# A change to a kernel

A Trainium2 kernel in raw Bass. Each change is traced through the code before it is run; then its result is given, and at the end why.

## The inputs

The reference program's inputs, by name, type and shape:

~~~text
x: float32 [2, 512, 128]
ctx_1024: float32 [2, 77, 128]
mask_BxS2_ik0: int32 [2, 77]
L0_xattn_Wq: float32 [128, 128]
L0_xattn_Wk: float32 [128, 128]
L0_xattn_Wv: float32 [128, 128]
L0_xattn_Wo: float32 [128, 128]
L0_ffn_ln1_w: float32 [128]
L0_ffn_ln1_b: float32 [128]
L0_ffn_q_w: float32 [128, 128]
L0_ffn_q_b: float32 [128]
L0_ffn_k_w: float32 [128, 128]
L0_ffn_k_b: float32 [128]
L0_ffn_v_w: float32 [128, 128]
L0_ffn_v_b: float32 [128]
L0_ffn_o_w: float32 [128, 128]
L0_ffn_o_b: float32 [128]
L0_ffn_ln2_w: float32 [128]
L0_ffn_ln2_b: float32 [128]
L0_ffn_router_w: float32 [128, 16]
L0_ffn_fc1_w: float32 [16, 128, 512]
L0_ffn_fc1_b: float32 [16, 512]
L0_ffn_fc2_w: float32 [16, 512, 128]
L0_ffn_fc2_b: float32 [16, 128]
L1_xattn_Wq: float32 [128, 512]
L1_xattn_Wk: float32 [128, 512]
L1_xattn_Wv: float32 [128, 512]
L1_xattn_Wo: float32 [512, 128]
L1_xattn_bo: float32 [128]
L1_ffn_Wqkv: float32 [384, 128]
L1_ffn_bqkv: float32 [384]
L1_ffn_Wo: float32 [128, 128]
L1_ffn_bo: float32 [128]
L1_ffn_g1: float32 [128]
L1_ffn_be1: float32 [128]
L1_ffn_g2: float32 [128]
L1_ffn_be2: float32 [128]
L1_ffn_Wg: float32 [8, 128]
L1_ffn_W1: float32 [8, 128, 512]
L1_ffn_b1: float32 [8, 512]
L1_ffn_W2: float32 [8, 512, 128]
L1_ffn_b2: float32 [8, 128]
L2_xattn_Wq: float32 [1024, 128]
L2_xattn_Wk: float32 [1024, 128]
L2_xattn_Wv: float32 [1024, 128]
L2_xattn_Wu: float32 [128, 1024]
L2_xattn_bu: float32 [128]
L2_xattn_qn_w: float32 [64]
L2_xattn_qn_b: float32 [64]
L2_xattn_kn_w: float32 [64]
L2_xattn_kn_b: float32 [64]
L2_ffn_norm1_w: float32 [128]
L2_ffn_norm2_w: float32 [128]
L2_ffn_wq: float32 [128, 128]
L2_ffn_wk: float32 [128, 128]
L2_ffn_wv: float32 [128, 128]
L2_ffn_wo: float32 [128, 128]
L2_ffn_router_w: float32 [128, 8]
L2_ffn_sh_gate: float32 [128, 256]
L2_ffn_sh_up: float32 [128, 256]
L2_ffn_sh_down: float32 [256, 128]
L2_ffn_e_gate: float32 [8, 128, 256]
L2_ffn_e_up: float32 [8, 128, 256]
L2_ffn_e_down: float32 [8, 256, 128]
L3_xattn_Wq: float32 [1024, 128]
L3_xattn_Wk: float32 [1024, 128]
L3_xattn_Wv: float32 [1024, 128]
L3_xattn_Wo: float32 [128, 1024]
L3_xattn_bo: float32 [128]
L3_ffn_gate_v: float32 [8, 128]
L3_ffn_gate_g: float32 [8]
L3_ffn_gate_b: float32 [8]
L3_ffn_w1_v: float32 [8, 512, 128]
L3_ffn_w1_g: float32 [8, 512]
L3_ffn_b1: float32 [8, 512]
L3_ffn_w2_v: float32 [8, 128, 512]
L3_ffn_w2_g: float32 [8, 128]
L3_ffn_b2: float32 [8, 128]
~~~

## The kernel

This version passes the check below. Parts that the changes do not touch are left out, as marked.

~~~python
from contextlib import ExitStack
import numpy as np
import concourse.bass as bass
from concourse import mybir
ALU = mybir.AluOpType
ACT = mybir.ActivationFunctionType
F32 = mybir.dt.float32
BF16 = mybir.dt.bfloat16
I32 = mybir.dt.int32
AX_X = mybir.AxisListType.X
P = 128
B = 2
S = 512
TB = S // P
NT = B * TB
KV = 77
# ... lines 17 to 22 left out
HALF, CHUNKS = 8 * KV, 5
CHUNKED = CHUNKS * P
XATTN = [
    dict(G=1, H=16, dh=8, mask=True, qk_norm=False, bias=False),
    dict(G=4, H=8, dh=64, mask=False, qk_norm=False, bias=True),
    dict(G=8, H=16, dh=64, mask=False, qk_norm=True, bias=True),
    dict(G=8, H=16, dh=64, mask=False, qk_norm=False, bias=True),
]
MOE = [
    dict(E=16, C=4, act=ACT.Gelu, W=1028),
    dict(E=8, C=4, act=ACT.Relu, W=1028),
    dict(E=8, C=2, act=ACT.Silu, W=768),
    dict(E=8, C=4, act=ACT.Silu, W=1028),
]
CAPACITY = 2 * -(-B * S // 16)
# ... lines 38 to 43 stand in the diff
    p = np.arange(P)
    f = np.float32
    return {
        "ident": np.eye(P, dtype=f),
        "headmask": (p[:, None] // DS == np.arange(HS)).astype(f),
        "halfmask": (p[:, None] // 64 == np.arange(2)).astype(f),
        "later": np.triu(np.ones((P, P), f), 1) * f(-1e30),
        "before": np.triu(np.ones((P, P), f)),
        "firstness": np.broadcast_to(16.0 - np.arange(16, dtype=f), (P, 16)),
        "neghalf": np.full((P, 16), -0.5, f),
        "ones": np.ones((P, P), f),
        "nought": np.zeros((P, CHUNKED - HALF), f),
        "places": np.broadcast_to(np.arange(1, P + 1, dtype=f), (P, P)),
        "queue": np.broadcast_to(np.arange(E0, dtype=f) * CAPACITY - 1, (P, E0)),
    }
def queue_constants():
    e = np.arange(8)
    wide = lambda v: np.broadcast_to(np.asarray(v, np.float32).reshape(1, -1), (P, np.size(v)))
    return {
# ... lines 63 to 69 stand in the diff
    row = lambda v: np.broadcast_to(v.reshape(1, -1), (P, v.size))
    blocks = dict(constants())
    blocks["ctxT"] = inp["ctx_1024"].transpose(2, 0, 1).reshape(P, B * KV)
    for l in range(4):
        n = f"L{l}_xattn_"
        out = inp[n + ("Wu" if l == 2 else "Wo")]
        if l >= 2:
            wq, wk, wv, out = inp[n + "Wq"].T, inp[n + "Wk"].T, inp[n + "Wv"].T, out.T
# ... lines 78 to 80 left out
        in_rows = lambda v: v.reshape(G, P, P).transpose(1, 0, 2).reshape(P, G * P)
        blocks[f"x{l}_wk"], blocks[f"x{l}_wv"] = wk, wv
        blocks[f"x{l}_wq"] = wq if l == 2 else in_rows(wq.T)
        blocks[f"x{l}_wo"] = in_rows(out)
        if l:
            blocks[f"x{l}_bo"] = row(inp[n + ("bu" if l == 2 else "bo")])
# ... lines 87 to 118 left out
    return blocks
def expert_layout(inp):
    up = lambda w: w
    down = lambda w: w.reshape(w.shape[0], -1, P, P).transpose(0, 2, 1, 3).reshape(w.shape[0], P, -1)
    bias = lambda v: v.reshape(v.shape[0], 4, P).transpose(0, 2, 1)
    out = []
    out.append(np.concatenate([up(inp["L0_ffn_fc1_w"]), down(inp["L0_ffn_fc2_w"]), bias(inp["L0_ffn_fc1_b"])], 2))
    out.append(np.concatenate([up(inp["L1_ffn_W1"]), down(inp["L1_ffn_W2"]), bias(inp["L1_ffn_b1"])], 2))
    m = "L2_ffn_"
    routed = np.concatenate([inp[m + "e_gate"], inp[m + "e_up"], down(inp[m + "e_down"])], 2)
    shared = np.concatenate([inp[m + "sh_gate"][None], inp[m + "sh_up"][None], down(inp[m + "sh_down"][None])], 2)
    out.append(np.concatenate([routed, shared]))
    m = "L3_ffn_"
    out.append(np.concatenate([inp[m + "w1_v"].transpose(0, 2, 1), down(inp[m + "w2_v"].transpose(0, 2, 1)), bias(inp[m + "b1"])], 2))
    return out
def cuts(at):
    return [at[n][0] + at[n][2] for n in ("x0_wo", "m0_b2", "m1_b2", "m2_router", "m3_b2")]
# ... lines 136 to 142 stand in the diff
            return ctx.enter_context(nc.sbuf_tensor(name, shape, dt))
        def sem(name):
            return ctx.enter_context(nc.semaphore(name))
        def sems(names):
            return [sem(n) for n in names.split()]
        ends = cuts(at)
        held = sb("held", [P, ends[-1]])
        def w(name, lo=0, hi=None):
            a, r, c = at[name]
            return held[0:r, a + lo:a + (c if hi is None else hi)]
        x_res = sb("x_res", [P, NT * P])
        r_res = sb("r_res", [P, NT * P])
        xT_all = sb("xT_all", [P, NT * P])
        keys_of_tokens = sb("keys_of_tokens", [P, B * 16 * KV])
        values_out_all = sb("values_out_all", [P, B * 2 * CHUNKED])
        wexp = sb("wexp", [P, 2, 1028])
        mask_i = sb("mask_i", [P, B, 4 * KV], I32)
        stats = sb("stats", [P, NT, 6])
        mv = sb("mv", [P, NT, 2])
        var = sb("var", [P, 4, 16])
        rstd = sb("rstd", [P, 4, 16])
        small = sb("small", [P, 4, 64])
        arena = sb("arena", [P, ARENA])
# ... lines 166 to 172 stand in the diff
        act_pad = sb("act_pad", [P, 4])
        psum = ctx.enter_context(nc.psum_tensor("psum", [P, 8 * BANK], F32))
        def bank(n, lo, hi, rows=P):
            return psum[0:rows, n * BANK + lo:n * BANK + hi]
        def take(sizes):
            views, a = {}, 0
            for name, n in sizes.items():
                views[name] = arena[:, a:a + n]
                a += n
            assert a <= ARENA, a
            return views
        def two(v):
            return v.rearrange("p (j n) -> p j n", j=2)
        X = take(dict(qT=8192, E=4 * CHUNKED, PT=3 * CHUNKED, sq=2048, xn=NT * P))
        X2 = take(dict(qT=8192, qn=4096, qsq=4096, kn=2048, gap=768, E=4 * CHUNKED, PT=3 * CHUNKED))
# ... lines 188 to 212 left out
        k_rest, q_rest, xT_self = spare[:, 1536:2048], values_out_all[:, 0:S], values_out_all[:, S:2 * S]
        xn_self = U["xn"]
        ctxT_all = xT_all[:, :]
        H = take(dict(qkv=NT * 384, prod=4 * S, sc=128, cc=NT * P))
        M = take(dict(h=2 * 2048, s=2048, w2n=1024, s2=8 * P, diag=8 * P, gv=P, gwT=8, ga=P, gb=P, gc=P,
                      m12=256, pre=256, tot=16, mk=256, gT=NT * P, gates=NT * 16))
# ... lines 219 to 221 left out
        rows3 = arena[:, 0:8192].rearrange("p (e n) -> p e n", e=8)
        s1_all, s2_col = n_sum[:, 0:32], n_sum[:, 32:40]
        hT, sg, w2n = two(M["h"]), two(M["s"]), two(M["w2n"])
        D = take(dict(past_M=12032, w=2 * 1028, xin=4 * P, xe=2 * P, h=2 * 512, y=4 * P, back=16 * P, loc=256, slot=64))
# ... lines 226 to 231 stand in the diff
        x_stat, x_rstd, x_xn, x_xTp, x_xT = sems("x_stat x_rstd x_xn x_xTp x_xT")
        kn_ps, kn_ok, kT_ps, k_ps, v_ps, k_own, v_own = sems("kn_ps kn_ok kT_ps k_ps v_ps k_own v_own")
        ksq_ok, kvar_ok, krstd_ok = sems("ksq_ok kvar_ok krstd_ok")
        q_nat, centred = sems("q_nat centred")
# ... lines 236 to 249 left out
        m_stat, m_rstd, m_xn, m_xTp, m_xT, lg_ps, lg_ok = sems("m_stat m_rstd m_xn m_xTp m_xT lg_ps lg_ok")
        g_sub, g_exp, g_m, g_loc, gate_ok, gT_ps, gT_ok, b2_ps, b2_ok = sems(
# ... lines 252 to 257 left out
        d_stored = [sem(f"d_stored{n}") for n in range(4)]
        d_back = [sem(f"d_back{n}") for n in range(4)]
        slots_ok, d_hot = sems("slots_ok d_hot")
        d_T, d_xe, d_H, d_h, d_O, d_y, d_done = sems("d_T d_xe d_H d_h d_O d_y d_done")
        f_stat, f_rstd, f_done = sems("f_stat f_rstd f_done")
        cleared, tiles_ok, sent = sems("cleared tiles_ok sent")
        q_in = [sem(f"q_in{n}") for n in range(4)]
# ... lines 265 to 276 left out
            def then(self, instruction):
                self.n += 1
                instruction.then_inc(self.sem, 1)
                at = self.base + self.n
                self.eng.wait_ge(self.sem, at if self.i is None else self.i * self.per + at)
        AFTER0, HELD0, STORED0, BACK0 = E0, 2 + E0, 16 * (1 + E0 // 4), 16 * 4
# ... lines 283 to 287 left out
        WB = [[0, 0], [0, 0], [0, 0], [5, 4]]
# ... lines 289 to 462 left out
        def _(sp):
# ... lines 464 to 466 left out
            for n, end in enumerate(ends):
                sp.dma_start(held[:, first:end], packed[:, first:end]).then_inc(in_held[n], 16)
                first = end
                if n == 0:
                    sp.dma_start(mask_i[:, :, :], mask).then_inc(in_mask, 16)
# ... lines 472 to 475 left out
            def load0(e, side):
                src = experts[0].rearrange("e p n -> p e n")[:, bass.ds(e, 1), :]
                sp.dma_start(W0[side].unsqueeze(1), src).then_inc(w0_in[side], 16)
            def store_answer(e, side):
                sp.wait_ge(d_y, e + 3)
                dst = answers.rearrange("(e p) d -> p e d", p=P)[:, bass.ds(e, 1), :]
                sp.dma_start(dst, D["y"][:, side * P:(side + 1) * P].unsqueeze(1)).then_inc(d_stored[side], 16)
            def load_ahead(e, side):
                sp.wait_ge(d_O, e + 1)
                load0(e + 4, side)
            def store_split(u, b):
                q_rows = parts_q[u, b].rearrange("(p n) t -> p n t", n=3)
                first = 2 * (B * u + b) + 1
                for n, (k_ready, k_at, q_ready, q_at) in enumerate(((hi_ok, first, hi_ok, first + 1),
# ... lines 490 to 492 left out
                    sp.dma_start(parts_k[u, b, n].rearrange("(p n) t -> p n t", n=3),
                                 k_parts[:, n, :].unsqueeze(1).broadcast_to([P, 3, S])).then_inc(part_out[b], 16)
                    sp.wait_ge(q_ready, q_at)
                    sp.dma_start(q_rows[:, n, :], q_parts[:, n, :]).then_inc(part_out[b], 16)
            def load_group(u, x):
# ... lines 498 to 500 left out
                for n in range(3):
                    rows = slice(24 * n, 24 * n + 24)
# ... lines 503 to 530 left out
                                load(2, side, side)
            selfattn(0)
            sp.wait_ge(uo_ps, 4 * 2 * GROUPS)
            for side in range(2, 4):
# ... lines 535 to 541 stand in the diff
                    store_answer(i * 4 + k, k)
            for k in range(4):
                store_answer(E0 - 4 + k, k)
            def queues1():
                def weights(j):
# ... lines 547 to 568 stand in the diff
                sp.wait_ge(ye_ps, 2 + KB[l])
                if l == 2:
                    selfattn(1)
                else:
# ... lines 573 to 586 left out
        def _(pool):
# ... lines 588 to 630 left out
            def xattn(l):
                L = XATTN[l]
                all_tokens(x_stat, l + 1, x_rstd)
                if L["bias"]:
                    pool.wait_ge(x_xn, B * (l + 1))
                    x3 = x_res[:, :].rearrange("p (t d) -> p t d", d=P)
                    pool.tensor_tensor(x3, x3, w(f"x{l}_bo").unsqueeze(1).broadcast_to([P, NT, P]), ALU.add).then_inc(bias_ok, 1)
# ... lines 638 to 658 left out
            def selfattn(u):
# ... lines 660 to 662 left out
                for x in range(GROUPS):
# ... lines 664 to 672 left out
                    step.then(pool.tensor_tensor(top_rest, top_rest, parts[:, :, :, 1], ALU.subtract))
# ... lines 674 to 682 left out
            def queues():
                pool.wait_ge(slots_ok, 1)
                for side in range(4):
                    pool.wait_ge(d_stored[side], 16 * (1 + E0 // 4))
                for g, n in returns():
                    pool.indirect_dma_start(
                        D["back"][:, n * P:(n + 1) * P], None, answers,
# ... lines 690 to 706 stand in the diff
                gv = small[0:8, 0, 33:34]
                step.then(pool.tensor_tensor(gv, gv, half[0:8, 0:1], ALU.pow))
                pool.tensor_tensor(gv, gv, w("m3_gate_g"), ALU.mult).then_inc(n_pow, 1)
            def row_norms3():
# ... lines 711 to 714 left out
            def experts3():
                pool.wait_ge(n_s2, 2)
                with pool.Fori(0, 4) as i:
                    for side in range(2):
                        pool.wait_ge(w_in[side], i * 16 + 16 * (WB[3][side] + 1))
                        carry(5 + side)
                        pool.tensor_copy(s1_now[:, side, :], s1_all[:, bass.ds(i * 8 + side * 4, 4)])
# ... lines 722 to 746 left out
        def _(act):
# ... lines 748 to 791 left out
            def xattn(l):
# ... lines 793 to 822 left out
                for n in range(HALVES[l] + TURN):
                    at = FIRST_HALF[l] + n
                    if n < HALVES[l]:
                        act.wait_ge(e_sub, at + 1)
                        e = E4[l][:, n % 4, 0:HALF]
                        act.activation(e, e, ACT.Exp, scale=1.0 if L["mask"] else dh ** -0.5).then_inc(e_exp, 1)
# ... lines 829 to 841 left out
            def self_tokens(u, b, n):
# ... lines 843 to 845 left out
                else:
                    act.wait_ge(ut_ps, t_count(u, "own", "tokens"))
# ... lines 848 to 852 left out
            def self_projected(u, b, which, n):
                parts, rest, own = ((k_parts, k_rest, "s0_k_b"), (q_parts, q_rest, "s0_q_b"))[which]
                func, kw = (ACT.Identity, dict(bias=w(own))) if u == 0 else (ACT.Copy, {})
                if b == 0:
                    act.wait_ge(pj_ps, 3 * u + which + 1)
                    act.activation(parts[:, 0, :], bank(n, 0, BANK), func, **kw)
                    act.activation(rest, bank(n, 0, BANK), func, **kw).then_inc(hi_ok, 1)
                else:
                    act.wait_ge(ut_ps, t_count(u, "own", "kq"[which]))
# ... lines 862 to 864 left out
            def selfattn(u):
# ... lines 866 to 886 left out
                def tokens_out(b):
                    act.wait_ge(ut_ps, t_count(u, "tokens", b))
# ... lines 889 to 917 left out
            def moe_input(l):
                held_in(act, [1, 2, 3, 4][l])
                for b in range(B):
                    act.wait_ge(m_xTp, (l - 1) + b + 1)
                    act.activation(xT_all[:, b * S:(b + 1) * S], bank(XT[l] + b, 0, BANK), ACT.Copy).then_inc(m_xT, 1)
# ... lines 923 to 950 left out
            def experts(l):
# ... lines 952 to 988 left out
            def experts1():
                turned_gates(1)
                for j in range(TILES1):
                    act.wait_ge(w0_in[j % 4], 16 * (E0 // 4 + j // 4 + 1))
                    if j >= 2:
                        act.wait_ge(d_O, AFTER0 + j - 1)
                    act.wait_ge(d_H, AFTER0 + j + 1)
# ... lines 996 to 1000 left out
            def norms3():
                held_in(act, 4)
                block_done(act, 7)
                act.activation(M["gv"][0:8, :], w("m3_gate_v"), ACT.Square, accum_out=small[0:8, 0, 32:33]).then_inc(n_gv, 1)
# ... lines 1005 to 1046 left out
        def _(dve):
# ... lines 1048 to 1052 left out
            dve.sem_inc(d_y, 2)
            for side in range(4):
                dve.sem_inc(d_stored[side], 16)
            def mask_term():
                dve.wait_ge(in_mask, 16)
                step.then(dve.tensor_copy(mask_f, mask_i[:, :, :].rearrange("p b n -> p (b n)")))
                mask = mask_f.rearrange("p (b n) -> p b n", b=B).unsqueeze(2).broadcast_to([P, B, 2, 4 * KV])
                dve.tensor_scalar(ext, mask, 1.0, MASKED, ALU.subtract, ALU.mult).then_inc(ext_ok, 1)
# ... lines 1061 to 1092 left out
            def wide(v, n=TB):
                return v.unsqueeze(1).broadcast_to([P, n, P])
# ... lines 1095 to 1098 left out
            def centre_weights():
# ... lines 1100 to 1105 left out
                dve.memset(small[:, 1, 63:64], 0.0).then_inc(centred, 1)
# ... lines 1107 to 1114 left out
            def own_keys(l):
                keys = prepared(l)[0]
                if l == 0:
                    dve.wait_ge(k_ps, 1)
                    for b in range(B):
                        dve.tensor_tensor(heads_of(keys[:, b * 2 * HALF:(b + 1) * 2 * HALF]),
                                          bank(7, b * KV, (b + 1) * KV).unsqueeze(1).broadcast_to([P, HS, KV]),
                                          w("headmask").unsqueeze(2).broadcast_to([P, HS, KV]), ALU.mult).then_inc(k_own, 1)
# ... lines 1123 to 1158 left out
            def xattn(l):
# ... lines 1160 to 1208 left out
                for n in range(HALVES[l] + ADD):
# ... lines 1210 to 1222 left out
                    if n < HALVES[l]:
                        if n >= 4:
                            dve.wait_ge(pT_ps, at - 3)
                        dve.tensor_tensor(weights_of(n), scores_of(n), wide_heads(part(n, 0)), ALU.subtract).then_inc(e_sub, 1)
# ... lines 1227 to 1277 left out
            def selfattn(u):
                l = 2 * u
                def maximum(a):
# ... lines 1281 to 1286 left out
                    dve.tensor_reduce(top[:, x % 2, qt, j:j + 2], src, AX_X, ALU.max, negate=True).then_inc(us_ok, 1)
# ... lines 1288 to 1338 left out
            def experts_input(l, src):
                dve.wait_ge(m_rstd, MOE_AT[l] + 1)
                if l == 1:
                    scaled(src, src)
                    step.then(dve.tensor_tensor(tiles(src[:, :]), tiles(src[:, :]), wide(w("h_g1"), NT), ALU.mult))
                    for b in range(B):
                        a = src[:, b * S:(b + 1) * S]
                        dve.tensor_tensor(tiles(a), tiles(a), wide(w("h_be1")), ALU.add).then_inc(m_xn, 1)
# ... lines 1347 to 1351 left out
                if l == 3:
                    dve.tensor_tensor(logits[:, 0:NT * E_].rearrange("p (t e) -> p t e", e=E_),
                                      src.rearrange("p (t e) -> p t e", e=E_),
                                      w("m3_gate_b").unsqueeze(1).broadcast_to([P, NT, E_]), ALU.add).then_inc(lg_ok, 1)
# ... lines 1356 to 1362 left out
            def two_token():
# ... lines 1364 to 1384 left out
                dve.tensor_tensor(s4, s4, top.unsqueeze(2).broadcast_to([P, 2, 2, 16]), ALU.subtract).then_inc(t1_e, 1)
# ... lines 1386 to 1389 left out
                for j in range(B):
# ... lines 1391 to 1396 left out
                    dve.tensor_tensor(H["cc"][:, j * S:(j + 1) * S], prod[:, j, 0], prod[:, j, 1], ALU.add).then_inc(t1_av, 1)
# ... lines 1398 to 1404 left out
            def norms3():
                dve.wait_ge(n_gv, 1)
                dve.tensor_scalar(small[0:8, 0, 33:34], small[0:8, 0, 32:33], 1e-24, None, ALU.max).then_inc(n_max, 1)
                dve.wait_ge(n_pow, 1)
                dve.tensor_scalar(M["gv"][0:8, :], w("m3_gate_v"), small[0:8, 0, 33:34], None, ALU.mult).then_inc(n_pow, 1)
# ... lines 1410 to 1424 left out
            def gating(l):
# ... lines 1426 to 1439 left out
                else:
# ... lines 1441 to 1444 left out
                    dve.tensor_tensor(gc, LG, bc(small[:, 0, 0:NT]), ALU.subtract).then_inc(g_sub, 1)
# ... lines 1446 to 1449 left out
                if l == 0:
                    m12 = M["m12"].rearrange("p (k t e) -> p k t e", k=2, t=NT)
                    pre = M["pre"].rearrange("p (k t e) -> p k t e", k=2, t=NT)
                    step.then(dve.memset(pre[:, :, 0, :], 0.0))
                    for t in range(1, NT):
                        step.then(dve.tensor_tensor(pre[:, :, t, :], pre[:, :, t - 1, :], m12[:, :, t - 1, :], ALU.add))
                    dve.tensor_tensor(M["tot"], pre[:, 0, NT - 1, :], m12[:, 0, NT - 1, :], ALU.add).then_inc(g_m, 1)
                    dve.wait_ge(g_loc, 1)
                    step.then(dve.scalar_tensor_tensor(M["mk"], bank(0, 0, 2 * n), float(CAPACITY), M["m12"], ALU.is_le, ALU.mult))
                    step.then(dve.tensor_tensor(D["loc"], bank(0, 0, 2 * n), M["mk"], ALU.mult))
                    step.then(dve.tensor_tensor(ranks, D["loc"][:, 0:n], D["loc"][:, n:2 * n], ALU.add))
                    return
                if l == 2:
                    step.then(dve.tensor_reduce(small[:, 0, 0:NT], gc, AX_X, ALU.max))
                    dve.tensor_tensor(gc, gc, bc(small[:, 0, 0:NT]), ALU.subtract).then_inc(g_sub, 1)
                    dve.wait_ge(g_exp, 3)
                    step.then(dve.tensor_tensor(M["ga"][:, 0:n], m1, m2, ALU.add))
                    step.then(dve.tensor_tensor(ga, ga, gc, ALU.mult))
                    step.then(dve.tensor_reduce(total, ga, AX_X, ALU.add))
                    step.then(dve.reciprocal(total, total))
                    step.then(dve.tensor_tensor(G_, ga, bc(total), ALU.mult))
# ... lines 1471 to 1476 stand in the diff
                t3 = lambda v: v[:, 0:n].rearrange("p (t e) -> p t e", e=E_)
                e8 = lambda v: v.rearrange("p (e k) -> p e k", k=8)
                square = [P, 8, 8]
                m, pre, ga = t3(M["m12"]), t3(M["pre"]), t3(M["ga"])
                tiles_of, start = small[:, 0, 32:40], small[:, 0, 40:48]
                ended = small[:, 1, 32:40]
                dve.wait_ge(lg_ok, 1)
                top_mask(m, t3(logits), 0, shape)
                step.then(dve.memset(pre[:, 0, :], 0.0))
                for t in range(1, NT):
                    step.then(dve.tensor_tensor(pre[:, t, :], pre[:, t - 1, :], m[:, t - 1, :], ALU.add))
                dve.tensor_tensor(M["tot"][:, 0:E_], pre[:, NT - 1, :], m[:, NT - 1, :], ALU.add).then_inc(g_m, 1)
                dve.tensor_copy(gates[:, :, 0:E_], m).then_inc(gate_ok, 1)
                dve.wait_ge(g_loc, 2)
                step.then(dve.tensor_tensor(e8(M["mk"][:, 0:64]), bank(0, n, n + 8).unsqueeze(2).broadcast_to(square),
                                            w("r_steps").unsqueeze(1).broadcast_to(square), ALU.is_gt))
                step.then(dve.tensor_reduce(tiles_of, e8(M["mk"][:, 0:64]), AX_X, ALU.add))
                each = tiles_of.unsqueeze(1).broadcast_to(square)
                step.then(dve.tensor_tensor(e8(M["mk"][:, 64:128]), e8(w("r_ahead")), each, ALU.mult))
                step.then(dve.tensor_reduce(start, e8(M["mk"][:, 64:128]), AX_X, ALU.add))
# ... lines 1497 to 1510 stand in the diff
                    if j >= 2:
                        dve.wait_ge(d_H, AFTER0 + j - 1)
                    dve.tensor_copy(D["xe"][:, j % 2 * P:(j % 2 + 1) * P], bank(j % 2, 0, P)).then_inc(d_xe, 1)
# ... lines 1514 to 1524 stand in the diff
                for j in range(TILES1):
                    if j + 2 < TILES1:
                        features(j + 2)
# ... lines 1528 to 1534 stand in the diff
                dve.wait_ge(b2_ps, [1, 2, 0, 3][l])
                dve.wait_ge(gate_ok, [1, 2, 0, 3][l])
                dve.tensor_tensor(acc[:, :], acc[:, :], psum[:, BB[l] * BANK:(BB[l] + 2) * BANK], ALU.add).then_inc(b2_ok, 1)
                dve.wait_ge(b2_ok, [1, 2, 0, 3][l])
            def gates0():
# ... lines 1540 to 1542 left out
                bc = lambda v: v.unsqueeze(2).broadcast_to(shape)
                ga = M["ga"][:, 0:n].rearrange("p (t e) -> p t e", e=E_)
                G_ = gates[:, :, 0:E_]
                total = small[:, 0, 24:32]
                q3 = lambda v: v.rearrange("p (n e) -> p n e", e=E_)
                place = D["slot"][:, 0:16]
                step.then(dve.tensor_tensor(q3(M["pre"]), q3(M["mk"]),
                                            w("queue").unsqueeze(1).broadcast_to([P, 2 * NT, E_]), ALU.mult))
                step.then(dve.tensor_tensor(M["pre"], M["pre"], D["loc"], ALU.add))
                step.then(dve.tensor_reduce(place, q3(M["pre"]), AX_X, ALU.add))
                dve.tensor_copy(slot_i[:, 0:16], place).then_inc(slots_ok, 1)
# ... lines 1554 to 1564 left out
                step.then(dve.tensor_reduce(D["slot"][:, 48:64], q3(M["mk"]), AX_X, ALU.add))
            def experts(l):
# ... lines 1567 to 1591 left out
            def experts0():
                def features(e, side, i):
                    dve.wait_ge(d_T, e + 1)
                    dve.tensor_scalar(D["xe"][:, side % 2 * P:(side % 2 + 1) * P], bank(side % 2, 0, P),
                                      w("s0_ln2_w"), w("s0_ln2_b"), ALU.mult, ALU.add).then_inc(d_xe, 1)
                def answer(e, side, i):
                    dve.wait_ge(d_O, e + 1)
                    dve.wait_ge(d_stored[side], i * 16 + 16)
                    dve.tensor_copy(D["y"][:, side * P:(side + 1) * P], bank(4 + side % 2, 0, P)).then_inc(d_y, 1)
                def selected(e, side, i):
                    if not isinstance(e, int) or e > 1:
                        dve.wait_ge(d_T, e - 1)
                    dve.tensor_tensor(chosen[side % 2].rearrange("p (t c) -> p t c", c=P),
                                      w("places").unsqueeze(1).broadcast_to([P, NT, P]),
                                      ranks.rearrange("p (t e) -> p t e", e=E0)[:, :, bass.ds(e, 1)].broadcast_to([P, NT, P]),
                                      ALU.is_equal).then_inc(d_hot, 1)
# ... lines 1608 to 1621 left out
                for g in range(2 * B):
                    dve.wait_ge(d_back[g], 16 * 4)
                    for n in [n for group, n in returns() if group == g]:
                        a = x_res[:, n % NT * P:(n % NT + 1) * P]
                        last = dve.scalar_tensor_tensor(a, D["back"][:, n * P:(n + 1) * P], D["slot"][:, 48 + n:49 + n], a,
                                                        ALU.mult, ALU.add)
# ... lines 1628 to 1632 left out
            def last_norm():
# ... lines 1634 to 1639 left out
                dve.tensor_tensor(x_res[:, :], x_res[:, :], r_res[:, :], ALU.add).then_inc(f_done, 1)
# ... lines 1641 to 1660 left out
        def _(pe):
            pe.sem_inc(ye_ps, 2)
            ident = w("ident")
            mm, turn = pe.matmul, pe.transpose
            def prep(l):
# ... lines 1666 to 1670 left out
                if l == 1:
                    pe.wait_ge(d_h, 2 + E0)
                    pe.wait_ge(d_y, 2 + E0)
                elif l == 2:
                    pe.wait_ge(d_y, HELD0 + TILES1)
# ... lines 1676 to 1696 left out
                def slot(entry):
                    n = entry - (2 if l == 2 else 3)
                    if n >= 0:
                        kind, i = kinds[n], n % len(parts)
                        first = FIRST_A[l] if kind == "a" else FIRST_W[l]
                        pe.wait_ge({"a": a_ok, "w": w_ok, "vw": vw_ok}[kind], first + i + 1)
# ... lines 1703 to 1720 left out
                for b, half in parts:
# ... lines 1722 to 1726 left out
                    mm(psum[:, first + HALF:first + CHUNKED], wo[:, 0:P], w("nought"), start=True, stop=True).then_inc(w_ps, 1)
# ... lines 1728 to 1736 left out
            def xattn(l):
# ... lines 1738 to 1783 left out
                Q = qT_all.rearrange("p (b g t) -> p b g t", b=B, g=8)
                rows = halves_of(keys_of_tokens[:, 0:len(prep_parts(l)) * HALF], l)
                VW = halves_of(values_out_all[:, 0:len(prep_parts(l)) * CHUNKED], l, CHUNKED)
                def scores(n, at):
# ... lines 1788 to 1792 left out
                    for lo, hi, g in pieces(l == 2):
                        tokens = Q[:, b, 4 * half + g, i * P:(i + 1) * P] if l == 2 else xT_all[:, t * P:(t + 1) * P]
# ... lines 1795 to 1844 left out
            def self_projected(u, b, which, n):
                if b == 0:
                    pe.wait_ge(s_xT, 3 * u + 1)
                else:
                    pe.wait_ge(ut_ok, t_count(u, "own", "tokens"))
# ... lines 1850 to 1857 left out
            def selfattn(u):
# ... lines 1859 to 1938 left out
                def turn_tokens(b):
                    t_free("tokens", b)
                    pe.wait_ge(m_xn, 2 * l + b + 1)
                    turn_tiles(t_bank("tokens", b), xn_moe, b, ut_ps)
                def router(b):
                    E_ = MOE[l]["E"]
                    s_free("router", b)
                    pe.wait_ge(ut_ok, t_count(u, "tokens", b))
# ... lines 1947 to 1998 left out
            def experts_input(l, src):
                for b in range(B):
                    pe.wait_ge(m_xn, 2 * l + b + 1)
# ... lines 2002 to 2012 left out
            def two_token():
# ... lines 2014 to 2018 left out
                for t in range(NT):
                    mm(bank(t, 0, 384), xT_all[:, t * P:(t + 1) * P], w("h_wqkv"), start=True, stop=True).then_inc(qkv_ps, 1)
# ... lines 2021 to 2031 left out
            def norm_rows3():
                for n in range(2):
                    pe.wait_ge(n_diag, n + 1)
                    mm(bank(4 + n, 0, BANK), w("ones"), M["diag"][:, n * BANK:(n + 1) * BANK],
                       start=True, stop=True).then_inc(n_row, 1)
            def gating(l):
                E_ = MOE[l]["E"]
                if l == 0:
                    pe.wait_ge(g_m, 1)
                    mm(bank(0, 0, 256), w("before"), M["m12"], start=True, stop=True)
                    mm(bank(0, 0, 256), w("ones"), M["pre"], start=False, stop=True, skip_group_check=True)
                    mm(bank(0, P, 256), w("ones"), M["tot"].unsqueeze(1).broadcast_to([P, NT, E_]),
                       start=False, stop=True, skip_group_check=True).then_inc(g_loc, 1)
                elif l != 2:
                    turned_gates(l)
                    biases(l)
            def places1():
                n = NT * 8
                pe.wait_ge(g_m, 2)
# ... lines 2051 to 2056 stand in the diff
                    if j >= 2:
                        pe.wait_ge(d_xe, HELD0 + j - 1)
                    turn(bank(j % 2, 0, P), D["xin"][:, j % 4 * P:(j % 4 + 1) * P], ident).then_inc(d_T, 1)
                def hidden(j):
                    pe.wait_ge(w0_in[j % 4], 16 * (E0 // 4 + j // 4 + 1))
                    pe.wait_ge(d_xe, HELD0 + j + 1)
                    if j >= 2:
                        pe.wait_ge(d_h, HELD0 + j - 1)
                    for c in range(4):
                        last = mm(bank(2 + j % 2, c * P, (c + 1) * P), W0[j % 4][:, c * P:(c + 1) * P],
                                  D["xe"][:, j % 2 * P:(j % 2 + 1) * P], start=True, stop=True)
                    last.then_inc(d_H, 1)
                def output(j):
                    pe.wait_ge(d_h, HELD0 + j + 1)
                    if j >= 2:
                        pe.wait_ge(d_y, HELD0 + j - 1)
                    for c in range(4):
                        last = mm(bank(4 + j % 2, 0, P), D["h"][:, j % 2 * BANK + c * P:j % 2 * BANK + (c + 1) * P],
                                  W0[j % 4][:, BANK + c * P:BANK + (c + 1) * P], start=(c == 0), stop=(c == 3))
# ... lines 2076 to 2081 stand in the diff
                turned(1)
                hidden(0)
                for j in range(TILES1):
                    if j + 2 < TILES1:
                        turned(j + 2)
                    if j + 1 < TILES1:
# ... lines 2088 to 2106 left out
            def experts(l):
# ... lines 2108 to 2135 left out
                if l == 2:
                    pe.wait_ge(ut_ok, t_count(1, "tokens", B - 1))
# ... lines 2138 to 2142 left out
            def experts0():
                def queue(e, side, i):
# ... lines 2145 to 2149 left out
                    last.then_inc(d_T, 1)
# ... lines 2151 to 2158 left out
                def output(e, side, i):
                    pe.wait_ge(d_h, e + 3)
                    pe.wait_ge(d_y, e + 1)
# ... lines 2162 to 2164 left out
                    last.then_inc(d_O, 1)
# ... lines 2166 to 2171 left out
            for l in range(4):
# ... lines 2173 to 2186 left out
                else:
                    experts(l)
def kernel(**inputs):
    import concourse.bacc as bacc
    from concourse.bass_utils import run_bass_kernel_spmd
    inp = {k: np.asarray(v) for k, v in inputs.items()}
    blocks = layout(inp)
    at, first = {}, 0
    for name, block in blocks.items():
        at[name] = (first, block.shape[0], block.shape[1])
        first += block.shape[1]
    packed = np.zeros((P, first), np.float32)
    for name, block in blocks.items():
        a, rows, cols = at[name]
        packed[0:rows, a:a + cols] = block
    mask = np.ascontiguousarray(np.broadcast_to(np.tile(inp["mask_BxS2_ik0"], (1, 4)), (P, B, 4 * KV)))
    arrays = {"x": np.ascontiguousarray(inp["x"].reshape(B * S, P)), "mask": mask, "packed": packed}
# ... lines 2204 to 2218 stand in the diff
~~~

## The check

Each version is built for the chip and then run in the instruction-level simulator with its race detector on. The run must end, and the outputs must be finite and agree with the reference within bounds. A version can fail by a data race, a semaphore race, a deadlock, NaN or inf, wrong values, a read of memory that it has not written, or a refusal by the build. The simulator fills memory that was never written with NaN and refuses most reads of bytes that still belong to an earlier tile.

## Change 1, to the kernel above

~~~diff
--- before.py
+++ after.py
@@ -38,6 +38,7 @@
 E0 = 16
 SLOTS = E0 * CAPACITY
 TILES1 = B * S // P + 8 - 1
+ROWS_OUT = B * S + P
 assert CAPACITY == P
 HS, DS = 16, 8
 def constants():
@@ -63,7 +64,11 @@
         "r_steps": wide(P * e),
         "r_ahead": wide(P * (e[None, :] < e[:, None])),
         "r_within": wide(e[None, :] <= e[:, None]),
-        "r_tile": wide(np.arange(16)),
+        "r_tile": wide(np.arange(24)),
+        "r_first": wide(P * np.arange(24)),
+        "r_block": wide(np.arange(1, 17)),
+        "r_lane": np.arange(P, dtype=np.float32).reshape(-1, 1),
+        "r_dump": (B * S + P + np.arange(P, dtype=np.float32)).reshape(-1, 1),
     }
 def layout(inp):
     col = lambda v: v.reshape(-1, 1)
@@ -136,7 +141,7 @@
 def row_layout(inp):
     w1, w2 = inp["L3_ffn_w1_v"], inp["L3_ffn_w2_v"]
     return np.concatenate([w1.reshape(8, 4, P, P).transpose(0, 2, 1, 3).reshape(8, P, 4 * P), w2], 2)
-def program(nc, x, mask, packed, experts, rows, zeros, out, answers, queued, parts_q, parts_k, at):
+def program(nc, x, mask, packed, experts, rows, zeros, out, answers, sorted_out, tokens_in, parts_q, parts_k, at):
     ctx = ExitStack()
     with ctx:
         def sb(name, shape, dt=F32):
@@ -166,7 +171,9 @@
         pool_pad = sb("pool_pad", [P, 8])
         n_sum = sb("n_sum", [P, 40])
         slot_i = sb("slot_i", [P, 16], I32)
-        tile_e = sb("tile_e", [P, 16], I32)
+        tile_e = sb("tile_e", [P, 24], I32)
+        row_i = sb("row_i", [P, 24], I32)
+        lane_i = sb("lane_i", [P, 16], I32)
         s1_now = sb("s1_now", [P, 2, 4])
         ident_bf = sb("ident_bf", [P, P], BF16)
         later_bf = sb("later_bf", [P, P], BF16)
@@ -226,6 +233,9 @@
         ranks, row_sums = D["xin"][:, 0:P], D["xin"][:, 2 * P:2 * P + 64]
         chosen = [D["back"][:, n * 1024:(n + 1) * 1024] for n in range(2)]
         W0 = [wexp[:, 0, :], wexp[:, 1, :], D["w"][:, 0:1028], D["w"][:, 1028:2056]]
+        Z = take(dict(lane=1024, which=2 * 24 * 8, off=24, row=24, at=16, first=16))
+        lane_of = Z["lane"].bitcast(BF16).rearrange("p (n c) -> p n c", c=P)
+        place_of = Z["which"].bitcast(BF16).rearrange("p (n k j) -> p n k j", k=2, j=24)
         in_x, in_mask, stored, const_ok = sems("in_x in_mask stored const_ok")
         in_held = [sem(f"in_held{n}") for n in range(5)]
         dve_step, pool_step = sems("dve_step pool_step")
@@ -535,7 +545,7 @@
                 load0(side, side)
             for e in range(8):
                 sp.dma_start(rows3[:, e, :], rows[e]).then_inc(n_in, 16)
-            sp.dma_start(queued, zeros).then_inc(cleared, 16)
+            sp.dma_start(tokens_in[B * S:ROWS_OUT, :], zeros).then_inc(cleared, 16)
             with sp.Fori(0, E0 // 4 - 1) as i:
                 for k in range(4):
                     load_ahead(i * 4 + k, k)
@@ -547,22 +557,20 @@
                     e = sp.value_load(tile_e[0:1, j:j + 1], min_val=0, max_val=7)
                     src = experts[1].rearrange("e p n -> p e n")[:, bass.ds(e, 1), :]
                     sp.dma_start(W0[j % 4].unsqueeze(1), src).then_inc(w0_in[j % 4], 16)
-                def tokens(j):
-                    sp.dma_start(D["xin"][:, j % 4 * P:(j % 4 + 1) * P], queued[j * P:(j + 1) * P, :]).then_inc(q_in[j % 4], 16)
+                sp.wait_ge(m_xn, 2 + B)
+                sp.dma_start(tokens_in[0:B * S, :].rearrange("(t p) d -> p t d", p=P),
+                             r_res[:, :].rearrange("p (t d) -> p t d", d=P)).then_inc(sent, 16)
                 sp.wait_ge(tiles_ok, 1)
                 for j in range(4):
                     weights(j)
-                sp.wait_ge(sent, 16 * NT)
-                for j in range(4):
-                    tokens(j)
-                for j in range(TILES1):
-                    if j + 4 < TILES1:
-                        sp.wait_ge(d_T, AFTER0 + j + 1)
-                        tokens(j + 4)
-                        sp.wait_ge(d_O, AFTER0 + j + 1)
-                        weights(j + 4)
-                    sp.wait_ge(d_y, HELD0 + j + 1)
-                    sp.dma_start(answers[j * P:(j + 1) * P, :], D["y"][:, j % 4 * P:(j % 4 + 1) * P]).then_inc(d_stored[j % 4], 16)
+                for j in range(TILES1 - 4):
+                    sp.wait_ge(d_O, AFTER0 + j + 1)
+                    weights(j + 4)
+                for side in range(4):
+                    sp.wait_ge(d_back[side], BACK0 + 16 * len(range(side, TILES1, 4)))
+                for b in range(B):
+                    sp.dma_start(D["back"][:, b * S:(b + 1) * S].rearrange("p (t d) -> p t d", d=P),
+                                 sorted_out[b * S:(b + 1) * S, :].rearrange("(t p) d -> p t d", p=P)).then_inc(d_stored[b], 16)
             queues1()
             for l in range(2, 4):
                 n = MOE[l]["E"] + (l == 2)
@@ -690,17 +698,24 @@
                         bass.IndirectOffsetOnAxis(ap=slot_i[:, n:n + 1], axis=0))\
                         .then_inc(d_back[g], 16)
             def queues1():
+                def fetch(j):
+                    if j >= 4:
+                        pool.wait_ge(d_T, AFTER0 + j - 3)
+                    pool.indirect_dma_start(D["xin"][:, j % 4 * P:(j % 4 + 1) * P], None, tokens_in,
+                                            bass.IndirectOffsetOnAxis(ap=row_i[:, j:j + 1], axis=0)).then_inc(q_in[j % 4], 16)
+                def deliver(j):
+                    pool.wait_ge(d_y, HELD0 + j + 1)
+                    pool.indirect_dma_start(sorted_out, bass.IndirectOffsetOnAxis(ap=row_i[:, j:j + 1], axis=0),
+                                            D["y"][:, j % 4 * P:(j % 4 + 1) * P], None).then_inc(d_back[j % 4], 16)
                 pool.wait_ge(cleared, 16)
-                pool.wait_ge(m_xn, 2 + B)
+                pool.wait_ge(sent, 16)
                 pool.wait_ge(slots_ok, 2)
-                for t in range(NT):
-                    pool.indirect_dma_start(queued, bass.IndirectOffsetOnAxis(ap=slot_i[:, t:t + 1], axis=0),
-                                            r_res[:, t * P:(t + 1) * P], None).then_inc(sent, 16)
-                for side in range(4):
-                    pool.wait_ge(d_stored[side], STORED0 + 16 * len(range(side, TILES1, 4)))
-                for t in range(NT):
-                    pool.indirect_dma_start(D["back"][:, t * P:(t + 1) * P], None, answers,
-                                            bass.IndirectOffsetOnAxis(ap=slot_i[:, t:t + 1], axis=0)).then_inc(d_back[t // TB], 16)
+                for j in range(4):
+                    fetch(j)
+                for j in range(TILES1):
+                    deliver(j)
+                    if j + 4 < TILES1:
+                        fetch(j + 4)
             def router_norm3():
                 held_in(pool, 4)
                 pool.wait_ge(n_max, 2)
@@ -1471,6 +1486,23 @@
                     step.then(dve.memset(gates[:, :, E_:E_ + 1], 1.0))
                 if l != 2:
                     add_biases(l)
+            def places_in_tiles(n):
+                at, first = Z["at"][:, 0:n], Z["first"][:, 0:n]
+                slot = small[:, 0, 48:48 + n]
+                whole, lane = slot_i[:, 0:n], lane_i[:, 0:n]
+                step.then(dve.tensor_scalar(whole, slot, 1.0, None, ALU.subtract))
+                step.then(dve.tensor_scalar(lane, whole, P - 1, None, ALU.bitwise_and))
+                step.then(dve.tensor_tensor(first, whole, lane, ALU.subtract))
+                step.then(dve.tensor_scalar(at, lane, 1.0, None, ALU.add))
+                wide_j = [P, n, 24]
+                which = place_of[:, 0:n]
+                step.then(dve.tensor_tensor(which[:, :, 1, :], first.unsqueeze(2).broadcast_to(wide_j),
+                                            w("r_first").unsqueeze(1).broadcast_to(wide_j), ALU.is_equal))
+                dve.tensor_scalar(which[:, :, 0, :], which[:, :, 1, :], w("r_lane"), None, ALU.mult)
+                step.then(dve.tensor_tensor(which[:, :, 1, :], which[:, :, 1, :],
+                                            w("r_block", 0, n).unsqueeze(2).broadcast_to(wide_j), ALU.mult))
+                dve.tensor_tensor(lane_of[:, 0:n, :], at.unsqueeze(2).broadcast_to([P, n, P]),
+                                  w("places").unsqueeze(1).broadcast_to([P, n, P]), ALU.is_equal).then_inc(g_m, 1)
             def places1():
                 n, E_ = NT * 8, 8
                 shape = [P, NT, E_]
@@ -1497,14 +1529,21 @@
                 step.then(dve.tensor_tensor(ga, t3(bank(0, 0, n)), start.unsqueeze(1).broadcast_to(shape), ALU.add))
                 step.then(dve.tensor_tensor(ga, ga, m, ALU.mult))
                 step.then(dve.tensor_reduce(small[:, 0, 48:56], ga, AX_X, ALU.add))
-                dve.tensor_scalar(slot_i[:, 0:NT], small[:, 0, 48:56], 1.0, None, ALU.subtract).then_inc(slots_ok, 1)
+                places_in_tiles(NT)
+                dve.wait_ge(g_loc, 3)
+                off, row = Z["off"], Z["row"]
+                lanes, blocks = bank(1, 0, 24), bank(1, 24, 48)
+                step.then(dve.scalar_tensor_tensor(off, blocks, 0.0, w("r_dump").broadcast_to([P, 24]), ALU.is_equal, ALU.mult))
+                step.then(dve.tensor_scalar(row, blocks, float(P), -float(P), ALU.mult, ALU.add))
+                step.then(dve.tensor_tensor(row, row, lanes, ALU.add))
+                dve.tensor_tensor(row_i[:, 0:24], row, off, ALU.add).then_inc(slots_ok, 1)
                 step.then(dve.tensor_tensor(e8(M["mk"][:, 128:192]), e8(w("r_within")), each, ALU.mult))
                 step.then(dve.tensor_reduce(ended, e8(M["mk"][:, 128:192]), AX_X, ALU.add))
-                past = M["pre"][:, P:2 * P].rearrange("p (j e) -> p j e", e=8)
-                step.then(dve.tensor_tensor(past, ended.unsqueeze(1).broadcast_to([P, 16, 8]),
-                                            w("r_tile").unsqueeze(2).broadcast_to([P, 16, 8]), ALU.is_le))
-                step.then(dve.tensor_reduce(small[:, 1, 40:56], past, AX_X, ALU.add))
-                dve.tensor_scalar(tile_e[:, 0:16], small[:, 1, 40:56], 7.0, None, ALU.min).then_inc(tiles_ok, 1)
+                past = M["h"][:, 2048:2240].rearrange("p (j e) -> p j e", e=8)
+                step.then(dve.tensor_tensor(past, ended.unsqueeze(1).broadcast_to([P, 24, 8]),
+                                            w("r_tile").unsqueeze(2).broadcast_to([P, 24, 8]), ALU.is_le))
+                step.then(dve.tensor_reduce(small[:, 2, 0:24], past, AX_X, ALU.add))
+                dve.tensor_scalar(tile_e[:, 0:24], small[:, 2, 0:24], 7.0, None, ALU.min).then_inc(tiles_ok, 1)
             def experts1():
                 def features(j):
                     dve.wait_ge(d_T, AFTER0 + j + 1)
@@ -1514,11 +1553,11 @@
                 def answer(j):
                     dve.wait_ge(d_O, AFTER0 + j + 1)
                     if j >= 4:
-                        dve.wait_ge(d_stored[j % 4], STORED0 + 16 * (j // 4))
+                        dve.wait_ge(d_back[j % 4], BACK0 + 16 * (j // 4))
                     dve.tensor_copy(D["y"][:, j % 4 * P:(j % 4 + 1) * P], bank(4 + j % 2, 0, P)).then_inc(d_y, 1)
                 places1()
                 centre_weights()
-                dve.wait_ge(sent, 16 * NT)
+                dve.wait_ge(sent, 16)
                 add_biases(1)
                 features(0)
                 features(1)
@@ -1528,7 +1567,7 @@
                     answer(j)
                 for b in range(B):
                     r_ = r_res[:, b * S:(b + 1) * S]
-                    dve.wait_ge(d_back[b], BACK0 + 16 * TB)
+                    dve.wait_ge(d_stored[b], STORED0 + 16)
                     step.then(dve.tensor_tensor(r_, r_, D["back"][:, b * S:(b + 1) * S], ALU.add))
             def add_biases(l):
                 acc = r_res if l == 1 else x_res
@@ -2051,6 +2090,12 @@
                 mm(bank(0, n, n + 8), w("ones"), M["tot"][:, 0:8], start=True, stop=True)
                 mm(bank(0, 0, n), w("before"), M["m12"][:, 0:n], start=True, stop=True)
                 mm(bank(0, 0, n), w("ones"), M["pre"][:, 0:n], start=False, stop=True, skip_group_check=True).then_inc(g_loc, 1)
+            def rows_of_tiles(n):
+                pe.wait_ge(g_m, 3)
+                for i in range(n):
+                    last = mm(bank(1, 0, 48), lane_of[:, i, :], place_of[:, i].rearrange("p k j -> p (k j)"),
+                              start=(i == 0), stop=(i == n - 1))
+                last.then_inc(g_loc, 1)
             def experts1():
                 def turned(j):
                     pe.wait_ge(q_in[j % 4], 16 * (j // 4 + 1))
@@ -2076,6 +2121,7 @@
                     last.then_inc(d_O, 1)
                 places1()
                 turned_gates(1)
+                rows_of_tiles(NT)
                 biases(1)
                 pe.wait_ge(slots_ok, 2)
                 turned(0)
@@ -2204,15 +2250,16 @@
     for l, e in enumerate(expert_layout(inp)):
         arrays[f"experts{l}"] = np.ascontiguousarray(e)
     arrays["rows"] = np.ascontiguousarray(row_layout(inp))
-    arrays["zeros"] = np.zeros((TILES1 * P, P), np.float32)
+    arrays["zeros"] = np.zeros((P, P), np.float32)
     nc = bacc.Bacc("TRN2", target_bir_lowering=False, num_devices=1)
     ap = {n: nc.dram_tensor(n, a.shape, mybir.dt.from_np(a.dtype), kind="ExternalInput").ap() for n, a in arrays.items()}
     out = nc.dram_tensor("out", (B * S, P), F32, kind="ExternalOutput").ap()
     answers = nc.dram_tensor("answers", (SLOTS, P), F32, kind="Internal").ap()
-    queued = nc.dram_tensor("queued", (TILES1 * P, P), F32, kind="Internal").ap()
+    sorted_out = nc.dram_tensor("sorted_out", (ROWS_OUT, P), F32, kind="Internal").ap()
+    tokens_in = nc.dram_tensor("tokens_in", (ROWS_OUT, P), F32, kind="Internal").ap()
     parts_q = nc.dram_tensor("parts_q", (2, B, 3 * P, S), BF16, kind="Internal").ap()
     parts_k = nc.dram_tensor("parts_k", (2, B, 3, 3 * P, S), BF16, kind="Internal").ap()
     program(nc, ap["x"], ap["mask"], ap["packed"], [ap[f"experts{l}"] for l in range(4)], ap["rows"], ap["zeros"], out, answers,
-            queued, parts_q, parts_k, at)
+            sorted_out, tokens_in, parts_q, parts_k, at)
     r = run_bass_kernel_spmd(nc, [arrays], core_ids=[0])
     return r.results[0]["out"].reshape(B, S, P)
~~~

### Trace

1. Hunks in order.
- Constants: `ROWS_OUT = B*S + P` = 1152. `r_tile` grows to 24 columns. New are `r_first`, `r_block`, `r_lane` and `r_dump` = `B*S + P + p` = 1152+p.
- `program` takes `sorted_out` and `tokens_in` in place of `queued`.
- SBUF: `tile_e` [P,24], new `row_i` and `lane_i`. Arena views `Z`: lane 0:1024, which 1024:1408, off 1408:1432, row 1432:1456, at 1456:1472, first 1472:1488.
- SP: zeros go to `tokens_in[1024:1152]` (`cleared`); `r_res` is copied to `tokens_in[0:1024]` (`sent`); the weights loop changes; `sorted_out` is read back into `D["back"]` (`d_stored`).
- Pool: `fetch` gathers by `row_i` (`q_in`), `deliver` scatters by `row_i` (`d_back`).
- DVE: `places_in_tiles`, the row computation from bank 1, `past` moved to `M["h"][:, 2048:2240]`, and swapped waits on `d_back`, `d_stored` and `sent`.
- PE: `rows_of_tiles` writes bank 1, columns 0:48 (`g_m` 3, `g_loc` 3).
- Host: shapes of `zeros`, `sorted_out` and `tokens_in`.

2. Row index of a filled lane. TILES1 = 8+8-1 = 15. Token (p, t) with 1-based `slot` s gives `whole` = s-1, `lane` = whole & 127, `first` = whole - lane and `at` = lane+1. `which[:,t,1,j]` is 1 when first = 128j. `which[:,t,0,j]` is that flag times p, and `which[:,t,1,j]` then becomes the flag times t+1. `lane_of[p,t,c]` = (lane == c). The matmul sums over p and t, so `lanes[c,j]` = p and `blocks[c,j]` = t+1 for the token at lane c of tile j. Then `row` = 128(t+1) - 128 + p = 128t+p and `off` = 0. For t=3, p=5 this is 389, which matches the `(t p) d` layout of `tokens_in`. The bf16 values (at most 127 and 8) are exact.

3. Row index of an empty lane. Does `r_dump` = 1152+p run past the 1152-row tensors? With `blocks` = 0, `row` = 0·128 - 128 + 0 = -128 and `off` = 1152+c. So `row_i` = 1024+c, in the range 1024..1151. The `-float(P)` term brings it in bounds. Those rows of `tokens_in` are the zeroed ones, and Pool has `wait_ge(cleared, 16)`. Within one scatter the indices are unique.

4. Scatter destinations across `deliver(j)`. Every `deliver` writes all 128 rows named by `row_i[:, j]` into `sorted_out`. There are 1024 tokens in 15×128 = 1920 lanes, so 896 lanes are empty, spread over at least 7 tiles. A tile fills from lane 0 upward, so every tile that is not full has lane 127 empty and writes row 1151. At least 7 DMAs therefore write row 1151.

What orders them? `deliver(j)` waits only for `d_y >= HELD0+j+1`. `answer(j)` waits for `d_back[j%4] >= BACK0+16*(j//4)`, which is completion of `deliver(j-4)`. Through DVE order, `deliver(j)` follows the completion of delivers up to j-4, and nothing orders it after j-1.
- The `fetch` wait on `d_T` leads back to the `q_in` of an older `fetch`, not to the `d_back` of `deliver(j-1)`.
- For all non-full tiles to be ordered no two may be neighbours, nor may two lie among 11 to 14 (the last `fetch` is issued behind `deliver(10)`), which allows at most 7 among 15 (0, 2, 4, 6, 8, 10, 12). At least 7 exist, and exactly 7 only when they are the wholly empty tiles 8 to 14, which are neighbours.
- The Trainium skill page "DMA: Bandwidth & Descriptors" states that two DMAs on the same queue or engine are not ordered, and that only the completion semaphore orders them.

Two unordered DMA writes hit the same DRAM row of `sorted_out` for every possible routing. The dump rows are never read, but this is a write-write race. The old code scattered to unique slots only.

5. Same-engine neighbours in `places_in_tiles`. `dve.tensor_scalar(which[:, :, 0, :], which[:, :, 1, :], ...)` has no `step.then`. The next instruction overwrites `which[:, :, 1, :]` in place, a write after read on one engine with no wait. The Trainium skill page "VectorE: DVE Perf Modes" measures staleness for read-after-write; on this write-after-read case the Trainium skill does not say. The read itself follows the `step.then` on the `is_equal`. PE's read of `which[:,:,0,:]` comes after `g_m` 3, which a later DVE instruction raises. The waited in-place multiply lies in between. This is a possible race report, earlier than step 4.

6. Bank 1. PE writes it after `g_m >= 3`. DVE reads it after `g_loc >= 3` and finishes before `slots_ok` 2. `turned(1)` overwrites bank 1 after `pe.wait_ge(slots_ok, 2)`. The last PSUM read is under `step.then`, ahead of the instruction that raises `slots_ok`, so that overwrite is ordered. `turned_gates(1)` and `biases(1)` run beside it on PE, and their banks (`BB`, the gT banks) are left out. If either uses bank 1 while ACT reads it, that is a further race. Each new DVE instruction takes at most one PSUM tensor input.

7. Semaphore counts.
- `g_m`: 1 after layer 0, 2 in `places1`, 3 new. `g_loc`: 1, 2, 3 new. The printed layer-2 and layer-3 gating lines do not use them.
- `d_back[side]` starts at BACK0 = 64. Sides 0..2 get 4 delivers (128) and side 3 gets 3 (112). SP waits for exactly 64+64 and 64+48.
- `answer(4)` waits for 80, `answer(14)` for `d_back[2]` 112. Only one deliver per side is in flight, since `deliver(j+4)` needs `answer(j+4)`.
- `d_stored[b]` goes from STORED0 = 80 to 96, and DVE waits for 96.
- `sent` reaches 16 once.
- `q_in[j%4]` reaches 16(j//4+1). `fetch(j+4)` waits for `d_T >= AFTER0+j+1`, which is `turned(j)`, a consumer of the previous count.

8. Deadlock. Pool runs fetch 0..3, deliver 0, fetch 4, and so on. `deliver(0)` needs `answer(0)`, which needs `output(0)`. On PE that follows `turned(2)` and needs fetches up to 2 only. In general `output(j)` follows `turned(j+2)`, and `fetch(j+2)` is issued after `deliver(j-2)`, so no cycle forms. `g_loc` 3 comes after `turned_gates(1)`, which depends on `gate_ok`, raised before `places_in_tiles`. SP issues the `sent` copy before it waits on `tiles_ok`.

9. Remaining memory.
- Every token has one slot, so rows 0..1023 of `sorted_out` are all written before SP's `d_back` waits pass.
- `r_res` is read by the SP copy after `m_xn >= 4`, and `add_biases(1)` waits for `sent`.
- `Z` occupies arena 0:1488 and `past` occupies 2048:2240, both inside `M["h"]`, which layer 1's experts do not use for their hidden values (they use `D["h"]`); layer 1's `H["qkv"]` (arena 0:3072) lies over both. `rows3` (arena 0:8192, loaded for layer 3's norms) overlaps them, and its consumption point is left out.
- `small[:, 2, 0:24]` is written before it is read. Its other users are left out.

10. Operand legality. `bitwise_and` runs int32 to int32 with the immediate 127. `first` is an fp32 output from two int32 inputs, exact below 2^24. bf16 outputs go to SBUF, and the bf16 matmul has N=48 into fp32 PSUM. Whether the builder accepts the integer immediate is not shown. A refusal there would come first, but no printed rule demands one. SBUF growth is a few hundred bytes per partition.

11. Weighing. Index arithmetic, counts and liveness hold. The fault certain on every routing is in step 4: two scatters write the same dump row of `sorted_out`, with no completion wait between them. The unwaited write after read in step 5 is possible, earlier, and of the same kind. A build refusal from step 10 is less likely. The forecast is a data race. A pass would need the detector to overlook overlapping indirect DMA writes.

Verdict before the run: it fails with a data race (chance of passing: 30 in 100).

### Result

The version failed with a data race.

~~~text
RaceCondition: Single-core race (core 0)
WRITE(sorted_out) without proper synchronization with prior op WRITE(sorted_out) that updates d_back0 to 96, but this WRITE only waited on d_back0 >= 80. Both are SDMA packets (numbered per (queue, engine) ring, over the whole run, in the order their producers registered them): prior is packet #28 on SWDGE queue 0 (qPoolDynamic) engine 8; current is packet #30 on SWDGE queue 0 (qPoolDynamic) engine 8: same ring (engine 8), but no packet from #28 up to (not including) #30 carries DMB or WB, and a bit on the later packet itself orders nothing before it. Remedy: DMB or WB on the earlier packet (o [cut]
Prior Instruction I-996 :  PL DMACopy out=[dt.float32@sorted_out_set:[[128, 1152], [1, 128]]] in=[dt.float32@arena_set+15880:[[23680, 128], [1, 128]], dt.int32@row_i_set+4:[[24, 128], [1, 1]], R[Pool_last_index_994]] queue=qPoolDynamic mode=Copy oob_is_err=True cce_op=AluOpType.bypass single_packet=False ant_dge_precooked=False  update:S[d_back0]+=16
Current Instruction I-1004 :  PL DMACopy out=[dt.float32@sorted_out_set:[[128, 1152], [1, 128]]] in=[dt.float32@arena_set+16008:[[23680, 128], [1, 128]], dt.int32@row_i_set+5:[[24, 128], [1, 1]], R[Pool_last_index_1002]] queue=qPoolDynamic mode=Copy oob_is_err=True cce_op=AluOpType.bypass single_packet=False ant_dge_precooked=False  update:S[d_back1]+=16
~~~

## Trying a fix

Step 4 found it: the prior scatter, `row_i_set+4`, is `deliver(4)`, which raises `d_back0` to 96; the current one, `row_i_set+5`, is `deliver(5)`, ordered only after 80. Both write dump rows of `sorted_out`. Each `deliver` must await its predecessor's full `d_back` count.

~~~diff
--- before.py
+++ after.py
@@ -706,4 +706,6 @@
                 def deliver(j):
                     pool.wait_ge(d_y, HELD0 + j + 1)
+                    if j >= 1:
+                        pool.wait_ge(d_back[(j - 1) % 4], BACK0 + 16 * ((j - 1) // 4 + 1))
                     pool.indirect_dma_start(sorted_out, bass.IndirectOffsetOnAxis(ap=row_i[:, j:j + 1], axis=0),
                                             D["y"][:, j % 4 * P:(j % 4 + 1) * P], None).then_inc(d_back[j % 4], 16)
~~~

`deliver(5)` now waits for `d_back0` at 96, and the chain orders every earlier scatter too. The next increment of an awaited semaphore comes from `deliver(j + 3)`, issued after the wait, so the counts stay sound. The awaited scatter needs nothing from later Pool work, so no cycle forms. Totals for SP are unchanged. The risk is a second fault later in the run, in the `sorted_out` read-back or in arena reuse. Chance of passing: 85 in 100.

The patched version passed the check.

The pass confirms that the missing wait between scatters was the fault; the patched version was not run on a chip. The patch cures it for the check and keeps the gather and scatter by `row_i`. It gives up overlap between scatters, and Pool issues the `fetch` behind each only after that wait. "Each `deliver` must await its predecessor's full `d_back` count" is too strong: `deliver(0)` has none, and dump rows private to a tile, through `r_dump` and `off` with `ROWS_OUT` and `zeros` grown to match, would need no wait.

## Why change 1 failed

The rule is on the Trainium skill page "DMA: Bandwidth & Descriptors": the writes of two DMAs on one queue or engine are not ordered by sharing it, and a wait on the earlier one's completion semaphore is what orders them. Before the change the scatter into `queued` went to unique slots, so no two scatters shared a row. On a chip the dump-row writes would be unordered too, but SP reads back only rows 0 to 1023, so by the code the output is unharmed.

On a chip. Only the checker objects to this; by the code and the pages no harm to the result on a chip follows (not run).

The trace in hindsight. Step 4 decided it, and its count makes the overlap certain for every routing. The pair in the message fits.

The patched version keeps the unwaited write after read on `which[:, :, 1, :]` from step 5, so the check accepts it; that settles nothing about the chip. It also keeps the bank 1 use (step 6) and the integer immediate (step 10), which settles both doubts for the check. Steps 6, 7 and 9 rested partly on left-out lines: the banks of `turned_gates` and `biases`, any later uses of `g_m` and `g_loc`, the consumer of `rows3`, and other users of `small[:, 2]`.

To carry over. When a change adds indirect scatters that send unused lanes to dump rows, work out the dump index per DMA and check whether two scatters that can be in flight together name the same row; sharing a queue does not order them, a wait on the earlier one's completion semaphore does.
